# A change to a kernel

A Trainium2 kernel in raw Bass. Each change is traced through the code before it is run; then its result is given, and at the end why.

## The inputs

From the reference program:

~~~python
kernel_name = 'mk_vit_tower_d1_tok_img2048_r4_2ebb69'
~~~

The reference program's inputs, by name, type and shape:

~~~text
x: float32 [4, 1, 128, 128]
L0_tok_blocks: float32 [512, 64]
L0_attn_w_qkv: float32 [1536, 512]
L0_attn_w_proj: float32 [512, 512]
L0_attn_b_proj: float32 [512]
L0_ffn_up_weight: float32 [2048, 512]
L0_ffn_down_weight: float32 [512, 2048]
L0_ffn_up_scale: float32 [2048]
L0_ffn_down_scale: float32 [512]
L0_ffn_output_scale: float32 [1]
~~~

## The kernel

This version passes the check below. Parts that the changes do not touch are left out, as marked.

~~~python
import concourse.bass as bass
from concourse import mybir
from contextlib import ExitStack
P = 128
B, HW, K8 = 4, 128, 8
L = (HW // K8) ** 2
TOK = B * L
PIX = K8 * K8
C = 512
HD = 32
HID = 2048
CT = C // P
TT = TOK // P
TPB = L // P
ST = HID // P
CH = 4 * P
TPC = CH // P
NH = P // HD
G1 = P + NH
BIAS, ONE = 64, 96
XW = ONE + 2
HALF = 0.5
WARM = 5
LN_EPS = 1e-5
ATT_EPS = 1e-15
def vit_tower(nc, uf_t, uf_tok, blocks, blocks_t, w_qkv, w_proj, b_proj, w_up, w_down, up_scale, down_scale,
              out_scale, out):
    f32, f32r = mybir.dt.float32, mybir.dt.float32r
    ALU = mybir.AluOpType
    ACT = mybir.ActivationFunctionType
    with ExitStack() as ctx:
        def sb(name, shape, dt=f32):
            return ctx.enter_context(nc.sbuf_tensor(name, shape, dt))
        def early(*specs):
            with ExitStack() as short:
                return [short.enter_context(nc.sbuf_tensor(n, s, d)) for n, s, d in specs]
        def sem(name):
            return ctx.enter_context(nc.semaphore(name))
# ... lines 39 to 42 left out
        k_again, g_hi, g_lo, blk, uft, sq_junk = early(
            ("k_again", [P, 2, 4, C], f32), ("g_hi", [P, 2, C], f32r), ("g_lo", [P, 2, C], f32r),
            ("blk", [P, CT, PIX], f32), ("uft", [P, TT, PIX], f32), ("sq_junk", [P, TT, PIX], f32))
        _, _, kq_full = early(("k_too", [P, 2, 4, C], f32), ("g_too", [P, 4, C], f32), ("kq_full", [P, 2, C], f32))
        dn_raw = sb("dn_raw", [P, ST, C])
        q0_hi, q0_lo = early(("q0_hi", [P, CT, CH], f32r), ("q0_lo", [P, CT, CH], f32r))
        x2t1_hi, x2t1_lo = sb("x2t1_hi", [P, CT, CH], f32r), sb("x2t1_lo", [P, CT, CH], f32r)
# ... lines 50 to 52 left out
        u1, u2, ma, mb, xa, xa_hi, xa_lo = early(
            ("u1", [P, TOK], f32r), ("u2", [P, TOK], f32r), ("ma", [P, 2 * C], f32r), ("mb", [P, 2 * C], f32r),
            ("xa", [P, TT, XW], f32), ("xa_hi", [P, TT, XW], f32r), ("xa_lo", [P, TT, XW], f32r))
        x2 = sb("x2", [P, 2, C])
        up_sgn, dn_sgn = sb("up_sgn", [P, 2, CT, P], f32r), sb("dn_sgn", [P, 2, C], f32r)
# ... lines 58 to 62 left out
        at_lo = sb("at_lo", [P, 2, CT, P], f32r)
        h_sb = sb("h_sb", [P, TT, C])
        v_hi, v_lo = sb("v_hi", [P, CT, G1], f32r), sb("v_lo", [P, CT, G1], f32r)
        vk = sb("vk", [P, CT, G1])
        vk_hi, vk_lo = sb("vk_hi", [P, 2, CT, G1], f32r), sb("vk_lo", [P, 2, CT, G1], f32r)
        (bp_b,) = early(("bp_b", [P, C], f32))
        ds_b = sb("ds_b", [P, C])
        os_b = sb("os_b", [P, 1])
        us = sb("us", [P, ST])
        ident = sb("ident", [P, P])
        mean_w = sb("mean_w", [P, P])
        pick = sb("pick", [P, P])
        mask = sb("mask", [P, G1])
        sqb, sqa = sb("sqb", [P, CT]), sb("sqa", [P, TT])
        shift, sd0 = sb("shift", [P, 2]), sb("sd0", [P, 1])
        st1, mv1 = sb("st1", [P, TT, 6]), sb("mv1", [P, TT, 2])
        ve1, sd1, y1, t1, rs1, rr1, es1 = (sb(n, [P, TT]) for n in ("ve1", "sd1", "y1", "t1", "rs1", "rr1", "es1"))
        st2, mv2 = sb("st2", [P, TT, 6]), sb("mv2", [P, TT, 2])
        ve2, sd2, y2, t2, rs2 = (sb(n, [P, TT]) for n in ("ve2", "sd2", "y2", "t2", "rs2"))
        den, rden = sb("den", [P, 2, CT, NH]), sb("rden", [P, 2, CT, NH])
        ps = ctx.enter_context(nc.psum_tensor("ps", [P, 8, C], f32))
# ... lines 84 to 104 left out
            sem("m_done"), sem("m_hi"), sem("m_lo"), sem("m_dup"), sem("vh_done"), sem("vl_done"))
        kq_done, kq_hi, kq_lo = sem("kq_done"), sem("kq_hi"), sem("kq_lo")
        kq_copy, kq_plo = sem("kq_copy"), sem("kq_plo")
        g_done, gh_done, gl_done = sem("g_done"), sem("gh_done"), sem("gl_done")
        vk_done, vk_full, vkh_done, vkl_done = sem("vk_done"), sem("vk_full"), sem("vkh_done"), sem("vkl_done")
        out_done, att_done = sem("out_done"), sem("att_done")
        t_done, th_done, tl_done = sem("t_done"), sem("th_done"), sem("tl_done")
        wph_done, wpl_done = sem("wph_done"), sem("wpl_done")
        proj_done, h2_done, ve2_done, sd2_done, rs2_done, x2_done = (
            sem("proj_done"), sem("h2_done"), sem("ve2_done"), sem("sd2_done"), sem("rs2_done"), sem("x2_done"))
        upsgn_done, dnsgn_done, up_done, dn_done = sem("upsgn_done"), sem("dnsgn_done"), sem("up_done"), sem("dn_done")
        relu_done, hidh_done, hidl_done, acc_done, mul_done, fin_done = (
            sem("relu_done"), sem("hidh_done"), sem("hidl_done"), sem("acc_done"), sem("mul_done"), sem("fin_done"))
        fin_v = sem("fin_v")
        v_step = sem("v_step")
        order = [("kq", u) for u in range(4)] + [("M", 1), ("M", 2), ("kq", 4), ("kq", 5), ("G", 0), ("kq", 6), ("kq", 7),
                                                 ("G", 1), ("kq", 8), ("kq", 9), ("VK", 0), ("kq", 10), ("VK", 1)]
        order += [("kq", 11), ("kq", 12), ("out", 0), ("kq", 13), ("G", 2), ("out", 1), ("aT", 0), ("kq", 14),
                  ("kq", 15), ("G", 3), ("out", 2), ("VK", 2), ("aT", 1), ("out", 3), ("VK", 3), ("aT", 2),
                  ("proj", 0), ("aT", 3), ("proj", 1), ("ln", 0), ("proj", 2), ("xT", 0), ("ln", 1), ("proj", 3),
                  ("out", 4), ("xT", 1), ("ln", 2), ("out", 5), ("xT", 2), ("ln", 3), ("aT", 4), ("proj", 4),
                  ("xT", 3)]
        shared = [key for key in order if key[0] in ("G", "aT", "xT")]
        side = [[("ln", 4), ("aT", 5)], [("xT", 4)], []]
        for i in range(TPC + 1, TT):
            side += [[("proj", i), ("ln", i)], [("out", i + 1)] if i + 1 < TT else [], [("xT", i)]]
            side += [[("aT", i + 1)]] if i + 1 < TT else []
        ffn = [("up", 0), ("up", 1)] + [(kind, s + (kind == "up") * 2) for s in range(6) for kind in ("down", "up")]
        for step, more in zip(ffn, side):
            order += [step] + more
        turns = {key: n for n, key in enumerate([key for key in order if key[0] in ("aT", "xT")])}
        kq_bank = 3 * [0, 1, 2, 3] + [2, 3, 0, 1]
        def bank_of(kind, i):
            if (kind, i) in shared:
                return 4 + shared.index((kind, i)) % 2
            return 6 if kind == "aT" else 7
        def low_half_of(key):
            return (gl_done, key[1] + 1) if key[0] == "G" else (tl_done, turns[key] + 1)
        acc_bank = [[2, 3, 4, 5], [6, 7, 2, 3]]
        g_cols = [slice(g * P, (g + 1) * P) for g in range(CT)]
        x2t = [(x2t0_hi, x2t0_lo), (x2t1_hi, x2t1_lo)]
        three = [(0, 0), (0, 1), (1, 0)]
        qs, vs, gs, vks, wps, ats, xas, ks = (((q0_hi, q0_lo), (q1_hi, q1_lo)), (v_hi, v_lo), (g_hi, g_lo),
                                              (vk_hi, vk_lo), (wp_hi, wp_lo), (at_hi, at_lo), (xa_hi, xa_lo),
                                              (k_hi, k_lo))
        def is_k(u):
            return u < 4 or 8 <= u < 12
        def k_tile(u):
            return u if u < 4 else u - 4
        def out_banks(i):
            return 2 * (i % 2) if i < TPC + 2 else 6
        def proj_bank(i):
            return 6 + i % 2 if i <= TPC else 7
        def two_banks(first):
            return ps[:, first:first + 2, 0:2 * G1].rearrange("p a (g c) -> p a g c", g=2)
        block = ctx.enter_context(nc.Block())
        @block.sync
        def _(sp):
            w_v = w_qkv.rearrange("(t p) c -> p t c", p=P)
            sp.dma_start(blk[:], blocks.rearrange("(t p) j -> p t j", p=P)).then_inc(ld_blk, 16)
            sp.dma_start(bt[PIX:P, :], blocks_t).then_inc(ld_sq, 16)
            sp.dma_start(bt[0:PIX, :], blocks_t).then_inc(ld_bt, 16)
            for i, col in enumerate((C, 0, 2 * C)):
                for half in range(2):
                    rows = slice(2 * half, 2 * half + 2)
                    sp.dma_start(w_sb[:, rows, col:col + C], w_v[:, rows, col:col + C]).then_inc(ld_w[2 * i + half], 16)
                    if i == 0 and half == 0:
                        sp.dma_start(uf_raw[0:PIX, :], uf_t).then_inc(ld_uf, 16)
                        sp.dma_start(uf_raw[PIX:P, :], uf_t).then_inc(ld_uf, 16)
                if i == 0:
                    sp.dma_start(uft[:], uf_tok).then_inc(ld_uft, 16)
# ... lines 176 to 183 left out
            for i in range(4):
                cols = slice(i * HID // 4, (i + 1) * HID // 4)
                sp.dma_start(up_raw[:, :, cols], up_v[:, :, cols]).then_inc(ld_up[i], 16)
            sp.wait_ge(h_bias, TT)
            sp.dma_start(ds_b[:], down_scale.to_broadcast([P, C])).then_inc(ld_ds, 16)
            sp.wait_ge(vk_done, B)
# ... lines 190 to 193 left out
            out_v = out.rearrange("(t p) c -> p t c", p=P)
            for t in range(TPC):
                sp.wait_ge(fin_done, t + 1)
                sp.dma_start(out_v[:, t, :], h_sb[:, t, :]).then_inc(st_out, 16)
            for t, finished, count in ((4, fin_done, 5), (5, fin_done, 6), (6, fin_v, 1), (7, fin_v, 2)):
                sp.wait_ge(finished, count)
                sp.dma_start(out_v[:, t, :], h_sb[:, t, :]).then_inc(st_out, 16)
            sp.wait_ge(st_out, 16 * TT)
        @block.gpsimd
        def _(pool):
# ... lines 204 to 248 left out
            pool.wait_ge(ld_wp, 16)
            nc.gpsimd.tensor_scalar(wp_hi[:], wp_raw[:], 1.0, 0.0, ALU.mult, ALU.add).then_inc(wph_done, 1)
            pool.wait_ge(wph_done, 1)
            nc.gpsimd.tensor_tensor(wp_lo[:], wp_raw[:], wp_hi[:].bitcast(f32), ALU.subtract).then_inc(wpl_done, 1)
            pool.wait_ge(ld_bp, 16)
            def add_bias(tiles):
                for t in tiles:
                    pool.wait_ge(h_stat, t + 1)
                    nc.gpsimd.tensor_tensor(h_sb[:, t, :], h_sb[:, t, :], bp_b[:], ALU.add).then_inc(h_bias, 1)
# ... lines 258 to 274 left out
            pool.wait_ge(ld_os, 32)
            nc.gpsimd.tensor_scalar(ds_b[:], ds_b[:], os_b[:, 0:1], 0.0, ALU.mult, ALU.add).then_inc(ds_done, 1)
            for t in range(TPC + 2):
                pool.wait_ge(mul_done, t + 1)
                nc.gpsimd.tensor_tensor(h_sb[:, t, :], scaled[:, t % 2, :], h_sb[:, t, :], ALU.add).then_inc(fin_done, 1)
        @block.scalar
        def _(act):
# ... lines 282 to 294 left out
            def high_halves(a, b, cols, bank, done, count, hi, lo, dup):
                high_half(a, cols, bank, done, count, hi)
                duplicates(a, b, cols, bank, count, lo, dup)
            def high_half(a, cols, bank, done, count, hi):
                act.wait_ge(done, count)
                nc.scalar.activation(a[0:ONE + 1, cols], ps[0:ONE + 1, bank, :], ACT.Copy).then_inc(hi, 1)
            def duplicates(a, b, cols, bank, count, lo, dup):
                act.wait_ge(lo, count)
                nc.scalar.activation(b[BIAS:BIAS + 1, cols], ps[BIAS:BIAS + 1, bank, :], ACT.Copy).then_inc(dup, 1)
                nc.scalar.activation(a[PIX:P, cols], ps[0:PIX, bank, :], ACT.Copy).then_inc(dup, 1)
# ... lines 305 to 307 left out
            act.wait_ge(sqa_done, 1)
            for t in range(TT):
                act.wait_ge(h_done, t + 1)
                nc.scalar.activation(h_sb[:, t, :], ps[:, t % 3, :], ACT.Identity,
# ... lines 312 to 316 left out
            def sign_up(step, c):
                nc.scalar.activation(up_sgn[:, step % 2], up_raw[:, :, bass.ds(c * P, P)], ACT.Sign).then_inc(upsgn_done, 1)
            def sign_down(step, c):
                nc.scalar.activation(dn_sgn[:, step % 2], dn_raw[:, c, :], ACT.Sign).then_inc(dnsgn_done, 1)
            def relu(step, c, wait):
                act.wait_ge(up_done, wait)
                nc.scalar.activation(hid[:, step % 2, :], ps[:, step % 2, :], ACT.Relu,
                                     scale=us[:, bass.ds(c, 1)]).then_inc(relu_done, 1)
            for kind, i in order:
                if kind == "M" and i == 1:
                    duplicates(ma, mb, slice(C, 2 * C), 5, 2, m_lo, m_dup)
                elif kind == "M":
                    act.wait_ge(m_done, 3)
                    act.wait_ge(v_zero, 2)
                    nc.scalar.activation(v_hi[0:BIAS + 1, :, 0:P],
                                         ps[0:BIAS + 1, 6, :].rearrange("p (g c) -> p g c", g=CT),
                                         ACT.Copy).then_inc(vh_done, 1)
                elif kind == "kq":
                    act.wait_ge(kq_done, i + 1)
                    if is_k(i):
# ... lines 337 to 339 left out
                        dst = k_hi[:, t % 4, :]
                    else:
                        dst = qs[i // 8][0][:, i % 4, :]
                    nc.scalar.activation(dst, ps[:, kq_bank[i], :], ACT.Relu).then_inc(kq_hi, 1)
# ... lines 344 to 349 left out
                elif kind == "G":
# ... lines 351 to 353 left out
                    nc.scalar.activation(g_hi[0:XW, i % 2, :], ps[0:XW, bank_of("G", i), :],
                                         ACT.Copy).then_inc(gh_done, 1)
                elif kind == "VK":
                    act.wait_ge(vk_full, i + 1)
                    if i >= 2:
                        act.wait_ge(out_done, TPB * (i - 1))
                    nc.scalar.activation(vk_hi[:, i % 2], vk[:], ACT.Copy).then_inc(vkh_done, 1)
                elif kind in ("aT", "xT"):
                    n = turns[(kind, i)]
                    act.wait_ge(t_done, n + 1)
                    src = ps[:, bank_of(kind, i), :].rearrange("p (g c) -> p g c", g=CT)
                    if kind == "aT":
                        if i >= 2:
                            act.wait_ge(proj_done, i - 1)
                        dst = at_hi[:, i % 2]
                    else:
                        dst = x2t[i // TPC][0][:, :, (i % TPC) * P:(i % TPC + 1) * P]
                    nc.scalar.activation(dst, src, ACT.Copy).then_inc(th_done, 1)
                elif kind == "proj":
                    act.wait_ge(ve2_done, i + 1)
                    nc.scalar.activation(sd2[:, i:i + 1], ve2[:, i:i + 1], ACT.Sqrt).then_inc(sd2_done, 1)
                    if i == 3:
# ... lines 376 to 378 left out
                        sign_up(1, 1)
                        act.wait_ge(ld_os, 32)
                elif kind == "up":
                    relu(i, i, i + 1)
                    if i == 1:
                        act.wait_ge(ld_dn[0], 16)
                        sign_down(0, 0)
                        act.wait_ge(ld_up[1], 16)
                    if i == 6:
                        act.wait_ge(ld_up[2], 16)
                    sign_up(i + 2, i + 2)
                elif kind == "down":
                    if i >= 1:
                        act.wait_ge(dn_done, i)
                        act.wait_ge(ld_dn[1 if i < 5 else 2], 16)
                    sign_down(i + 1, i + 1)
            act.wait_ge(ld_up[3], 16)
            act.wait_ge(ld_dn[3], 16)
            for first, downs, pairs in ((0, 0, 3), (ST, ST - 1, 1)):
                with act.Fori(pairs, ST // 2 - 2) as pair:
                    for d in range(2):
                        s = 2 * pair + d
                        act.wait_ge(dn_done, s + downs)
                        sign_down(d + 1, s + 1)
                        relu(d, s + 2, s + (first + 3))
                        sign_up(d, s + 4)
                for d in range(2):
                    s = ST - 4 + d
                    act.wait_ge(dn_done, downs + s)
                    sign_down(d + 1, s + 1)
                    relu(d, s + 2, first + s + 3)
                    if first == 0:
                        sign_up(d, d)
                if first == 0:
                    for s in range(4):
                        down = ST - 2 + s
                        if s == 2:
                            act.wait_ge(acc_done, TPC)
                        else:
                            act.wait_ge(dn_done, down - (s == 3))
                        sign_down(down + 1, (down + 1) % ST)
                        relu(s, s, ST + s + 1)
                        sign_up(s, s + 2)
                else:
                    act.wait_ge(dn_done, 2 * ST - 3)
                    sign_down(1, ST - 1)
        @block.vector
        def _(dve):
            steps = [0]
            def chain(ins):
                steps[0] += 1
                ins.then_inc(v_step, 1)
                dve.wait_ge(v_step, steps[0])
            def rsqrt(y, t, ve, sd, rs):
                chain(nc.vector.reciprocal(y, sd))
                chain(nc.vector.tensor_tensor(t, y, y, ALU.mult))
                chain(nc.vector.tensor_tensor(t, t, ve, ALU.mult))
                chain(nc.vector.tensor_scalar(t, t, -0.5, 1.5, ALU.mult, ALU.add))
                return nc.vector.tensor_tensor(rs, y, t, ALU.mult)
            nc.vector.memset(u2[PIX:P, :].bitcast(f32), 0.0).then_inc(u2_zero, 1)
            dve.wait_ge(u2_zero, 1)
            nc.vector.memset(u2[BIAS:BIAS + 1, :].bitcast(f32), 1.0).then_inc(u2_set, 1)
            nc.vector.memset(u2[ONE:ONE + 1, :].bitcast(f32), 1.0).then_inc(u2_set, 1)
            dve.wait_ge(sqb_done, CT)
            dve.wait_ge(ba_zero, 1)
            for col in (BIAS, ONE):
                nc.vector.tensor_copy(ba[:, :, col], sqb[:]).then_inc(ba_sq, 1)
            dve.wait_ge(ld_bt, 16)
            nc.vector.tensor_scalar(bt[0:PIX, :], bt[0:PIX, :], -HALF, None, ALU.add).then_inc(bt_mid, 1)
            mean = [ps[:, 7, n * P:(n + 1) * P].unsqueeze(1).to_broadcast([P, CT, P]) for n in range(2)]
            dve.wait_ge(mean_done, 1)
            nc.vector.tensor_tensor(bc0[:], ba[:], mean[0], ALU.subtract).then_inc(bc0_done, 1)
            dve.wait_ge(ld_uf, 32)
            nc.vector.tensor_scalar(u1[:], uf_raw[:], -HALF, None, ALU.add).then_inc(u1_hi, 1)
            dve.wait_ge(mean_done, 2)
# ... lines 454 to 461 left out
            dve.wait_ge(uft_mid, 1)
            chain(nc.vector.scalar_tensor_tensor(sq_junk[:], uft[:], 1.0 / PIX, uft[:], op0=ALU.mult, op1=ALU.mult))
            nc.vector.reduce_sum(sqa[:], sq_junk[:], mybir.AxisListType.X).then_inc(sqa_done, 1)
            def m_low(i):
                dve.wait_ge(m_hi, i + 1)
                dve.wait_ge(mb_zero, 1)
                cols = slice(i * C, (i + 1) * C)
                nc.vector.tensor_tensor(mb[0:ONE + 1, cols], ps[0:ONE + 1, 4 + i, :], ma[0:ONE + 1, cols].bitcast(f32),
                                        ALU.subtract).then_inc(m_lo, 1)
            for t in range(TT):
                dve.wait_ge(h_out, t + 1)
                nc.vector.bn_stats(st1[:, t, :], h_sb[:, t, :]).then_inc(h_stat, 1)
            m_low(0)
            dve.wait_ge(h_stat, TT)
            for t in range(TT):
                last = nc.vector.bn_aggr(mv1[:, t, :], st1[:, t, :])
            chain(last)
            nc.vector.tensor_scalar(ve1[:], mv1[:, :, 1], LN_EPS, None, ALU.add).then_inc(ve1_done, 1)
            def features():
                dve.wait_ge(sd1_done, 1)
                dve.wait_ge(ve1_done, 1)
                chain(rsqrt(y1[:], t1[:], ve1[:], sd1[:], rs1[:]))
                chain(nc.vector.tensor_tensor(rr1[:], rs1[:], rs1[:], ALU.mult))
                dve.wait_ge(xa_zero, 1)
                nc.vector.tensor_tensor(xa[:, :, 0:PIX], uft[:], rr1[:].unsqueeze(2).to_broadcast([P, TT, PIX]),
                                        ALU.mult)
                nc.vector.tensor_copy(xa[:, :, BIAS], rr1[:])
                chain(nc.vector.tensor_copy(xa[:, :, ONE], rs1[:]))
                nc.vector.scalar_tensor_tensor(es1[:], ve1[:], ATT_EPS, rs1[:], op0=ALU.mult, op1=ALU.mult)
                chain(nc.vector.tensor_copy(xa_hi[:], xa[:]))
                nc.vector.tensor_tensor(xa_lo[:], xa[:], xa_hi[:].bitcast(f32), ALU.subtract).then_inc(xa_done, 1)
            def hidden(slot, relu_wait, hi_wait):
                dve.wait_ge(relu_done, relu_wait)
                nc.vector.tensor_copy(hid_hi[:, slot, :], hid[:, slot, :]).then_inc(hidh_done, 1)
                dve.wait_ge(hidh_done, hi_wait)
                nc.vector.tensor_tensor(hid_lo[:, slot, :], hid[:, slot, :], hid_hi[:, slot, :].bitcast(f32),
                                        ALU.subtract).then_inc(hidl_done, 1)
            def scale_sums(chunk, i):
                t = chunk * TPC + i
                dve.wait_ge(acc_done, t + 1)
                if t == 0:
                    dve.wait_ge(ds_done, 1)
                if t >= 2:
                    dve.wait_ge(fin_done, t - 1)
                nc.vector.tensor_tensor(scaled[:, i % 2, :], ps[:, acc_bank[chunk][i], :], ds_b[:],
                                        ALU.mult).then_inc(mul_done, 1)
            features()
            m_low(1)
            for kind, i in order:
                if kind == "M" and i == 2:
                    dve.wait_ge(vh_done, 1)
                    nc.vector.tensor_tensor(v_lo[0:BIAS + 1, :, 0:P],
                                            ps[0:BIAS + 1, 6, :].rearrange("p (g c) -> p g c", g=CT),
                                            v_hi[0:BIAS + 1, :, 0:P].bitcast(f32), ALU.subtract).then_inc(vl_done, 1)
                elif kind == "kq" and i < 8:
                    dve.wait_ge(kq_hi, i + 1)
                    if is_k(i):
                        t = k_tile(i)
                        dst, hi = k_lo[:, t % 4, :], k_hi[:, t % 4, :]
                    else:
                        hi, dst = (half[:, i % 4, :] for half in qs[i // 8])
                    nc.vector.scalar_tensor_tensor(dst, ps[:, i % 4, :], 0.0, hi.bitcast(f32), op0=ALU.max,
                                                   op1=ALU.subtract).then_inc(kq_lo, 1)
                elif kind == "G":
                    dve.wait_ge(gh_done, i + 1)
                    nc.vector.tensor_tensor(g_lo[0:XW, i % 2, :], ps[0:XW, bank_of("G", i), :],
                                            g_hi[0:XW, i % 2, :].bitcast(f32), ALU.subtract).then_inc(gl_done, 1)
                elif kind == "VK":
                    dve.wait_ge(vk_done, i + 1)
                    if i == 0:
                        dve.wait_ge(mask_set, 2 * NH)
                    else:
                        dve.wait_ge(vkl_done, i)
                    nc.vector.tensor_tensor(vk[:].rearrange("p (a g) c -> p a g c", a=2), two_banks(6),
                                            mask[:].unsqueeze(1).unsqueeze(1).to_broadcast([P, 2, 2, G1]),
                                            ALU.mult).then_inc(vk_full, 1)
                    if i < 2:
                        dve.wait_ge(vkh_done, i + 1)
                        nc.vector.tensor_tensor(vk_lo[:, i % 2], vk[:], vk_hi[:, i % 2].bitcast(f32),
                                                ALU.subtract).then_inc(vkl_done, 1)
                elif kind == "out":
                    dve.wait_ge(out_done, i + 1)
                    if i == 0:
                        dve.wait_ge(wpl_done, 1)
                    else:
                        dve.wait_ge(att_done, 2 * i)
                    o = two_banks(out_banks(i))
                    chain(nc.vector.tensor_scalar(den[:, i % 2].rearrange("p (a g) h -> p a g h", a=2), o[:, :, :, P:G1],
                                                  es1[:, i:i + 1], None, ALU.add))
                    chain(nc.vector.reciprocal(rden[:, i % 2], den[:, i % 2]))
                    if i >= 2:
                        dve.wait_ge(t_done, turns[("aT", i - 2)] + 1)
                    for a in range(2):
                        nc.vector.tensor_tensor(
                            att[:, i % 2, a * 2 * P:(a + 1) * 2 * P].rearrange("p (g h d) -> p g h d", g=2, h=NH),
                            o[:, a, :, 0:P].rearrange("p g (h d) -> p g h d", h=NH),
                            rden[:, i % 2, 2 * a:2 * a + 2, :].unsqueeze(3).to_broadcast([P, 2, NH, HD]),
                            ALU.mult).then_inc(att_done, 1)
                elif kind in ("aT", "xT"):
                    n = turns[(kind, i)]
                    dve.wait_ge(th_done, n + 1)
                    src = ps[:, bank_of(kind, i), :].rearrange("p (g c) -> p g c", g=CT)
                    if kind == "aT":
                        dst, hi = at_lo[:, i % 2], at_hi[:, i % 2]
                    else:
                        cols = slice((i % TPC) * P, (i % TPC + 1) * P)
                        dst, hi = x2t[i // TPC][1][:, :, cols], x2t[i // TPC][0][:, :, cols]
                    nc.vector.tensor_tensor(dst, src, hi.bitcast(f32), ALU.subtract).then_inc(tl_done, 1)
                elif kind == "proj":
                    dve.wait_ge(proj_done, i + 1)
                    dve.wait_ge(h_bias, i + 1)
                    nc.vector.tensor_tensor(h_sb[:, i, :], ps[:, proj_bank(i), :], h_sb[:, i, :],
                                            ALU.add).then_inc(h2_done, 1)
                    dve.wait_ge(h2_done, i + 1)
                    chain(nc.vector.bn_stats(st2[:, i, :], h_sb[:, i, :]))
                    chain(nc.vector.bn_aggr(mv2[:, i, :], st2[:, i, :]))
                    nc.vector.tensor_scalar(ve2[:, i:i + 1], mv2[:, i, 1:2], LN_EPS, None,
                                            ALU.add).then_inc(ve2_done, 1)
                elif kind == "ln":
                    dve.wait_ge(sd2_done, i + 1)
                    one = slice(i, i + 1)
                    rsqrt(y2[:, one], t2[:, one], ve2[:, one], sd2[:, one], rs2[:, one]).then_inc(rs2_done, 1)
                    dve.wait_ge(rs2_done, i + 1)
                    if i == 0:
                        dve.wait_ge(kq_done, 16)
                    if i >= 2:
                        dve.wait_ge(t_done, turns[("xT", i - 2)] + 1)
                    nc.vector.tensor_scalar(x2[:, i % 2, :], h_sb[:, i, :], mv2[:, i, 0:1], rs2[:, i:i + 1],
                                            ALU.subtract, ALU.mult).then_inc(x2_done, 1)
                elif kind == "up":
                    if i >= 2:
                        dve.wait_ge(dn_done, i - 1)
                    hidden(i % 2, i + 1, i + 1)
            for chunk, downs, pairs in ((0, 0, 3), (1, ST - 1, 1)):
                first = chunk * ST
                with dve.Fori(pairs, ST // 2 - 1) as pair:
                    for d in range(2):
                        s = 2 * pair + d
                        dve.wait_ge(dn_done, s + (downs + 1))
                        hidden(d, s + (first + 3), s + (first + 3))
                if chunk == 0:
                    for s in range(4):
                        if s == 1:
                            dve.wait_ge(acc_done, TPC)
                        else:
                            dve.wait_ge(dn_done, ST - 1 if s == 0 else ST + s - 2)
                        hidden(s % 2, ST + s + 1, ST + s + 1)
                        if s < 2:
                            scale_sums(0, 2 * s)
                            scale_sums(0, 2 * s + 1)
                else:
                    for i in range(TPC):
                        scale_sums(1, i)
                    for i in (2, 3):
                        t = TPC + i
                        dve.wait_ge(mul_done, t + 1)
                        nc.vector.tensor_tensor(h_sb[:, t, :], scaled[:, i % 2, :], h_sb[:, t, :],
                                                ALU.add).then_inc(fin_v, 1)
        @block.tensor
        def _(pe):
# ... lines 622 to 638 left out
            def centred(i):
                col = (C, 0, 2 * C)[i]
                for t in range(CT):
                    if t % 2 == 0:
                        pe.wait_ge(ld_w[2 * i + t // 2], 16)
                    last = mm(ps[:, 4 + i, :], bc[:, t, :], w_sb[:, t, col:col + C], start=(t == 0), stop=(t == CT - 1))
                last.then_inc(m_done, 1)
# ... lines 646 to 650 left out
            pe.wait_ge(u2_set, 2)
            for t in range(TT):
                if t >= 3:
                    pe.wait_ge(h_out, t - 2)
# ... lines 655 to 657 left out
            centred(1)
            def up(step, chunk, wait):
                pe.wait_ge(upsgn_done, wait)
                for t in range(CT):
                    for part in range(2):
                        last = mm(ps[:, step % 2, :], up_sgn[:, step % 2, t, :], x2t[chunk][part][:, t, :],
                                  start=(part == 0 and t == 0), stop=(part == 1 and t == CT - 1))
                last.then_inc(up_done, 1)
            def down(step, chunk, wait, begin=False, end=False):
                pe.wait_ge(dnsgn_done, wait)
                pe.wait_ge(hidl_done, wait)
                for i in range(TPC):
                    if begin and chunk == 1 and i == 2:
                        pe.wait_ge(mul_done, 1)
                    if begin and chunk == 1 and i == 3:
                        pe.wait_ge(mul_done, 2)
                    for part, half in enumerate((hid_hi, hid_lo)):
                        last = mm(ps[:, acc_bank[chunk][i], :], half[:, step % 2, i * P:(i + 1) * P],
                                  dn_sgn[:, step % 2, :], start=(begin and part == 0), stop=(end and part == 1))
                    if end:
                        last.then_inc(acc_done, 1)
                if not end:
                    last.then_inc(dn_done, 1)
            for kind, i in order:
                if kind == "M":
                    if i == 2:
                        centred(2)
                elif kind == "kq":
                    if i < 4:
                        pe.wait_ge(h_out, TT)
                    elif i < 12:
                        pe.wait_ge(kq_lo, i - 3)
                    elif i < 14:
                        pe.wait_ge(kq_copy, i - 9)
                    else:
                        pe.wait_ge(att_done, 2)
                    if i in (0, 4):
                        pe.wait_ge(m_dup, 2 if i == 0 else 4)
                    if is_k(i):
                        t = k_tile(i)
                        cols = slice(t * P, (t + 1) * P)
                        mm(ps[:, kq_bank[i], :], u1[:, cols], ma[:, 0:C], start=True, stop=False)
                        mm(ps[:, kq_bank[i], :], u2[:, cols], mb[:, 0:C], start=False, stop=True).then_inc(kq_done, 1)
                    else:
                        chans = slice(C + (i % 4) * P, C + (i % 4 + 1) * P)
                        chunk = i // 8
                        cols = slice(chunk * CH, (chunk + 1) * CH)
                        mm(ps[:, kq_bank[i], :], ma[:, chans], u1[:, cols], start=True, stop=False)
                        mm(ps[:, kq_bank[i], :], mb[:, chans], u2[:, cols], start=False, stop=True).then_inc(kq_done, 1)
                elif kind == "G":
                    n = shared.index((kind, i))
                    if i == 0:
                        pe.wait_ge(xa_done, 1)
                        pe.wait_ge(m_dup, 4)
                    if n >= 2:
                        pe.wait_ge(*low_half_of(shared[n - 2]))
                    pe.wait_ge(kq_lo if i < 2 else kq_plo, (2, 4, 2, 4)[i])
                    for n in range(TPB):
                        t = i * TPB + n
                        for j, (a, b) in enumerate(three):
                            last = mm(ps[0:XW, bank_of("G", i), :], xas[a][:, t, :], ks[b][:, t % 4, :],
                                      start=(n == 0 and j == 0), stop=(n == TPB - 1 and j == 2))
                    last.then_inc(g_done, 1)
                elif kind == "VK":
                    if i == 0:
                        pe.wait_ge(vl_done, 1)
                        pe.wait_ge(v_one, 1)
                        pe.wait_ge(bc_done, 1)
                    else:
                        pe.wait_ge(vk_full, i)
                    pe.wait_ge(gl_done, i + 1)
                    o = two_banks(6)
                    for g in range(CT):
                        for j, (a, b) in enumerate(three):
                            last = mm(o[:, g // 2, g % 2, :], gs[a][0:XW, i % 2, g_cols[g]], vs[b][0:XW, g, :],
                                      start=(j == 0), stop=(j == 2))
                    last.then_inc(vk_done, 1)
                elif kind == "out":
                    b_i = i // TPB
                    pe.wait_ge(vkl_done, b_i + 1)
                    if i == 0:
                        pe.wait_ge(kq_lo, 8)
                    elif i == TPC:
                        pe.wait_ge(kq_plo, 8)
                    if i < 3:
                        pe.wait_ge(kq_copy, (2, 6, 8)[i])
                    elif i < TPC + 2:
                        pe.wait_ge(att_done, 2 * (i - 1))
                    else:
                        pe.wait_ge(h2_done, i)
                        pe.wait_ge(tl_done, turns[("aT", i - 1)] + 1)
                    o = two_banks(out_banks(i))
                    for g in range(CT):
                        for j, (a, b) in enumerate(three):
                            last = mm(o[:, g // 2, g % 2, :], qs[i // TPC][a][:, g, (i % TPC) * P:(i % TPC + 1) * P],
                                      vks[b][:, b_i % 2, g, :], start=(j == 0), stop=(j == 2))
                    last.then_inc(out_done, 1)
                elif kind in ("aT", "xT"):
                    if (kind, i) in shared:
                        pe.wait_ge(*low_half_of(shared[shared.index((kind, i)) - 2]))
                    elif kind == "aT":
                        pe.wait_ge(h2_done, i)
                    elif i < TT - 1:
                        pe.wait_ge(att_done, 2 * (i + 2))
                    if kind == "aT":
                        pe.wait_ge(att_done, 2 * (i + 1))
                        pe.wait_ge(ident_set, 1)
                        src = att[:, i % 2, :]
                    else:
                        pe.wait_ge(x2_done, i + 1)
                        src = x2[:, i % 2, :]
                    for g in range(CT):
                        last = nc.tensor.transpose(ps[:, bank_of(kind, i), g_cols[g]], src[:, g_cols[g]], ident[:])
                    last.then_inc(t_done, 1)
                elif kind == "proj":
                    if i < 2:
                        pe.wait_ge(vk_full, B)
                        pe.wait_ge(wpl_done, 1)
                    elif i <= TPC:
                        pe.wait_ge(h2_done, i - 1)
                    else:
                        pe.wait_ge(tl_done, turns[("xT", i - 1)] + 1)
                    pe.wait_ge(tl_done, turns[("aT", i)] + 1)
                    for g in range(CT):
                        for j, (a, b) in enumerate(three):
                            last = mm(ps[:, proj_bank(i), :], ats[a][:, i % 2, g, :], wps[b][:, g, :],
                                      start=(g == 0 and j == 0), stop=(g == CT - 1 and j == 2))
                    last.then_inc(proj_done, 1)
                elif kind == "up":
                    if i < 2:
                        pe.wait_ge(att_done, 2 * (TPC + 1))
                        pe.wait_ge(tl_done, turns[("xT", TPC - 1)] + 1)
                    else:
                        pe.wait_ge(relu_done, i - 1)
                    up(i, 0, i + 1)
                elif kind == "down":
                    if i == 0:
                        pe.wait_ge(att_done, 2 * (TPC + 2))
                    down(i, 0, i + 1, begin=(i == 0))
            for chunk, pairs in ((0, 3), (1, 1)):
                first = chunk * ST
                with pe.Fori(pairs, ST // 2 - 1) as pair:
                    for d in range(2):
                        s = 2 * pair + d
                        down(d, chunk, s + (first + 1))
                        pe.wait_ge(relu_done, s + (first + 1))
                        up(d, chunk, s + (first + 3))
                if chunk == 0:
                    pe.wait_ge(tl_done, len(turns))
                    for n in range(4):
                        step = ST - 2 + n
                        down(step, step // ST, step + 1, begin=(step == ST), end=(step == ST - 1))
                        pe.wait_ge(relu_done, ST + n - 1)
                        up(n, 1, ST + n + 1)
                else:
                    down(0, 1, 2 * ST - 1)
                    down(1, 1, 2 * ST, end=True)
def kernel(x, L0_tok_blocks, L0_attn_w_qkv, L0_attn_w_proj, L0_attn_b_proj, L0_ffn_up_weight, L0_ffn_down_weight,
           L0_ffn_up_scale, L0_ffn_down_scale, L0_ffn_output_scale):
# ... lines 817 to 822 left out
    uf_t = patches.transpose(2, 4, 0, 1, 3).reshape(PIX, TOK)
    uf_tok = patches.transpose(0, 1, 3, 2, 4).reshape(TT, P, PIX).transpose(1, 0, 2)
    arrays = {
        "uf_t": uf_t,
# ... lines 827 to 833 left out
        "w_down": np.asarray(L0_ffn_down_weight).T,
        "up_scale": np.asarray(L0_ffn_up_scale).reshape(ST, P).T,
        "down_scale": np.asarray(L0_ffn_down_scale).reshape(1, C),
        "out_scale": np.asarray(L0_ffn_output_scale).reshape(1, 1),
# ... lines 838 to 840 left out
    ins = [nc.dram_tensor(k, v.shape, mybir.dt.float32, kind="ExternalInput").ap() for k, v in arrays.items()]
    out = nc.dram_tensor("out", (TOK, C), mybir.dt.float32, kind="ExternalOutput").ap()
    vit_tower(nc, *ins, out)
    r = run_bass_kernel_spmd(nc, [arrays], core_ids=[0])
    return np.asarray(r.results[0]["out"]).reshape(B, L, C)
~~~

## The check

Each version is built for the chip and then run in the instruction-level simulator with its race detector on. The run must end, and the outputs must be finite and agree with the reference within bounds. A version can fail by a data race, a semaphore race, a deadlock, NaN or inf, wrong values, a read of memory that it has not written, or a refusal by the build. The simulator fills memory that was never written with NaN and refuses most reads of bytes that still belong to an earlier tile.

## Change 1, to the kernel above

~~~diff
--- before.py
+++ after.py
@@ -120,16 +120,15 @@
         order = [("kq", u) for u in range(4)] + [("M", 1), ("M", 2), ("kq", 4), ("kq", 5), ("G", 0), ("kq", 6), ("kq", 7),
                                                  ("G", 1), ("kq", 8), ("kq", 9), ("VK", 0), ("kq", 10), ("VK", 1)]
         order += [("kq", 11), ("kq", 12), ("out", 0), ("kq", 13), ("G", 2), ("out", 1), ("aT", 0), ("kq", 14),
-                  ("kq", 15), ("G", 3), ("out", 2), ("VK", 2), ("aT", 1), ("out", 3), ("VK", 3), ("aT", 2),
-                  ("proj", 0), ("aT", 3), ("proj", 1), ("ln", 0), ("proj", 2), ("xT", 0), ("ln", 1), ("proj", 3),
-                  ("out", 4), ("xT", 1), ("ln", 2), ("out", 5), ("xT", 2), ("ln", 3), ("aT", 4), ("proj", 4),
-                  ("xT", 3)]
+                  ("kq", 15), ("G", 3), ("aT", 1), ("out", 2), ("VK", 2), ("out", 3), ("aT", 2), ("proj", 0),
+                  ("VK", 3), ("ln", 0), ("proj", 1), ("aT", 3), ("xT", 0), ("ln", 1), ("proj", 2), ("ln", 2),
+                  ("proj", 3), ("xT", 1), ("ln", 3), ("xT", 2), ("out", 4), ("xT", 3)]
         shared = [key for key in order if key[0] in ("G", "aT", "xT")]
-        side = [[("ln", 4), ("aT", 5)], [("xT", 4)], []]
-        for i in range(TPC + 1, TT):
+        side = [[], [("aT", 4)]]
+        for i in range(TPC, TT):
             side += [[("proj", i), ("ln", i)], [("out", i + 1)] if i + 1 < TT else [], [("xT", i)]]
-            side += [[("aT", i + 1)]] if i + 1 < TT else []
-        ffn = [("up", 0), ("up", 1)] + [(kind, s + (kind == "up") * 2) for s in range(6) for kind in ("down", "up")]
+            side += [[("aT", i + 1)] if i + 1 < TT else []]
+        ffn = [("up", 0), ("up", 1)] + [(kind, s + (kind == "up") * 2) for s in range(8) for kind in ("down", "up")]
         for step, more in zip(ffn, side):
             order += [step] + more
         turns = {key: n for n, key in enumerate([key for key in order if key[0] in ("aT", "xT")])}
@@ -152,9 +151,11 @@
         def k_tile(u):
             return u if u < 4 else u - 4
         def out_banks(i):
-            return 2 * (i % 2) if i < TPC + 2 else 6
+            return 2 * (i % 2) if i <= TPC else 6
+        def vk_banks(i):
+            return 6 if i < B - 1 else 0
         def proj_bank(i):
-            return 6 + i % 2 if i <= TPC else 7
+            return 6 + i % 2 if i < TPC else 7
         def two_banks(first):
             return ps[:, first:first + 2, 0:2 * G1].rearrange("p a (g c) -> p a g c", g=2)
         block = ctx.enter_context(nc.Block())
@@ -394,7 +395,7 @@
                     sign_down(i + 1, i + 1)
             act.wait_ge(ld_up[3], 16)
             act.wait_ge(ld_dn[3], 16)
-            for first, downs, pairs in ((0, 0, 3), (ST, ST - 1, 1)):
+            for first, downs, pairs in ((0, 0, 4), (ST, ST - 1, 1)):
                 with act.Fori(pairs, ST // 2 - 2) as pair:
                     for d in range(2):
                         s = 2 * pair + d
@@ -431,8 +432,11 @@
                 dve.wait_ge(v_step, steps[0])
             def rsqrt(y, t, ve, sd, rs):
                 chain(nc.vector.reciprocal(y, sd))
-                chain(nc.vector.tensor_tensor(t, y, y, ALU.mult))
-                chain(nc.vector.tensor_tensor(t, t, ve, ALU.mult))
+                if ve.shape[1] == 1:
+                    chain(nc.vector.scalar_tensor_tensor(t, y, ve, y, op0=ALU.mult, op1=ALU.mult))
+                else:
+                    chain(nc.vector.tensor_tensor(t, y, y, ALU.mult))
+                    chain(nc.vector.tensor_tensor(t, t, ve, ALU.mult))
                 chain(nc.vector.tensor_scalar(t, t, -0.5, 1.5, ALU.mult, ALU.add))
                 return nc.vector.tensor_tensor(rs, y, t, ALU.mult)
             nc.vector.memset(u2[PIX:P, :].bitcast(f32), 0.0).then_inc(u2_zero, 1)
@@ -532,7 +536,7 @@
                         dve.wait_ge(mask_set, 2 * NH)
                     else:
                         dve.wait_ge(vkl_done, i)
-                    nc.vector.tensor_tensor(vk[:].rearrange("p (a g) c -> p a g c", a=2), two_banks(6),
+                    nc.vector.tensor_tensor(vk[:].rearrange("p (a g) c -> p a g c", a=2), two_banks(vk_banks(i)),
                                             mask[:].unsqueeze(1).unsqueeze(1).to_broadcast([P, 2, 2, G1]),
                                             ALU.mult).then_inc(vk_full, 1)
                     if i < 2:
@@ -592,7 +596,7 @@
                     if i >= 2:
                         dve.wait_ge(dn_done, i - 1)
                     hidden(i % 2, i + 1, i + 1)
-            for chunk, downs, pairs in ((0, 0, 3), (1, ST - 1, 1)):
+            for chunk, downs, pairs in ((0, 0, 4), (1, ST - 1, 1)):
                 first = chunk * ST
                 with dve.Fori(pairs, ST // 2 - 1) as pair:
                     for d in range(2):
@@ -725,8 +729,10 @@
                         pe.wait_ge(bc_done, 1)
                     else:
                         pe.wait_ge(vk_full, i)
+                    if i == B - 1:
+                        pe.wait_ge(att_done, 2 * (TPC - 1))
                     pe.wait_ge(gl_done, i + 1)
-                    o = two_banks(6)
+                    o = two_banks(vk_banks(i))
                     for g in range(CT):
                         for j, (a, b) in enumerate(three):
                             last = mm(o[:, g // 2, g % 2, :], gs[a][0:XW, i % 2, g_cols[g]], vs[b][0:XW, g, :],
@@ -741,8 +747,10 @@
                         pe.wait_ge(kq_plo, 8)
                     if i < 3:
                         pe.wait_ge(kq_copy, (2, 6, 8)[i])
-                    elif i < TPC + 2:
-                        pe.wait_ge(att_done, 2 * (i - 1))
+                    elif i == 3:
+                        pe.wait_ge(att_done, 4)
+                    elif i == TPC:
+                        pe.wait_ge(vk_full, B)
                     else:
                         pe.wait_ge(h2_done, i)
                         pe.wait_ge(tl_done, turns[("aT", i - 1)] + 1)
@@ -771,10 +779,10 @@
                     last.then_inc(t_done, 1)
                 elif kind == "proj":
                     if i < 2:
-                        pe.wait_ge(vk_full, B)
+                        pe.wait_ge(vk_full, B - 1)
                         pe.wait_ge(wpl_done, 1)
                     elif i <= TPC:
-                        pe.wait_ge(h2_done, i - 1)
+                        pe.wait_ge(h2_done, i if i == TPC else i - 1)
                     else:
                         pe.wait_ge(tl_done, turns[("xT", i - 1)] + 1)
                     pe.wait_ge(tl_done, turns[("aT", i)] + 1)
@@ -792,9 +800,9 @@
                     up(i, 0, i + 1)
                 elif kind == "down":
                     if i == 0:
-                        pe.wait_ge(att_done, 2 * (TPC + 2))
+                        pe.wait_ge(att_done, 2 * TPC)
                     down(i, 0, i + 1, begin=(i == 0))
-            for chunk, pairs in ((0, 3), (1, 1)):
+            for chunk, pairs in ((0, 4), (1, 1)):
                 first = chunk * ST
                 with pe.Fori(pairs, ST // 2 - 1) as pair:
                     for d in range(2):
~~~

### Trace

1. Inventory in diff order.
 - `order`, `side`, `ffn`: the schedule of all engines. It sets `shared` (banks 4/5), `turns`, and the number of unrolled up/down steps.
 - `out_banks`: out4 stays in 0,1; out5 moves to 6,7.
 - `vk_banks`: VK3 uses banks 0,1.
 - `proj_bank`: proj4 moves to 7.
 - ACT, DVE and PE loops: start pair 3 becomes 4.
 - `rsqrt`: a fused `scalar_tensor_tensor` for width 1.
 - VK on DVE and PE: the new bank, plus a wait on `att_done`.
 - out waits: out3 `att_done` 4; out4 `vk_full` 4; out5 to out7 take the else branch.
 - proj waits: `vk_full` 3; `h2_done` 4 for proj4.
 - down0: `att_done` 8.

2. Schedule by hand, with TT=8, TPB=2, TPC=4, ST=16. After G3: aT1, out2, VK2, out3, aT2, proj0, VK3, ln0, proj1, aT3, xT0, ln1, proj2, ln2, proj3, xT1, ln3, xT2, out4, xT3. `side` has 2+4·4=18 entries and `ffn` has 2+16=18, so `zip` drops nothing. The tail is up0; up1,aT4; down0,proj4,ln4; up2,out5; down1,xT4; up3,aT5; and so on to up7,aT7; down6,proj7,ln7; up8; down7,xT7; up9. Every out, aT, proj, ln and xT from 0 to 7 occurs once.

3. Shared banks: G0(4) G1(5) G2(4) aT0(5) G3(4) aT1(5) aT2(4) aT3(5) xT0(4) xT1(5) xT2(4) xT3(5). Turns: aT0–3 are 0–3, xT0–3 are 4–7, aT4=8, xT4=9, aT5=10, up to xT7=15. aT1 waits `tl_done` 1, aT2 `gl_done` 4, xT0 `tl_done` 3, xT3 `tl_done` 6; each names the previous user of its bank.

4. Does VK3 overwrite out2 in banks 0,1? It waits `pe.wait_ge(att_done, 2 * (TPC - 1))` = 6, which out2's second divide posts. Its reader uses `two_banks(vk_banks(i))` = banks 0,1, so writer and reader agree. out4 then reuses 0,1 after `vk_full` 4, the VK3 evacuation, and up0 and up1 follow `att_done` 10, the out4 evacuation. Closed by those three counts.

5. Is weakening proj0 to `vk_full` 3 safe? Banks 6,7 now last hold VK2, whose evacuation posts 3. proj0 takes 6 and proj1 takes 7; VK3 is elsewhere. proj2 waits `h2_done` 1 (bank 6), proj3 waits 2 (bank 7).

6. Can the new position of VK3 deadlock? ACT at aT2 waits `proj_done` 1. PE issues aT2 and then proj0, which asks `tl_done` 1 and `vk_full` 3, neither needing ACT's aT2. proj0 completes; ACT writes `at_hi`, DVE finishes aT2, then proj0. VK3 on PE needs `vk_full` 3, `att_done` 6 and `gl_done` 4, all earlier. DVE's VK3 also needs `vkl_done` 3, after ACT's VK2. ACT's VK3 needs `out_done` 4, issued before it on PE.
 One piece is hidden: DVE's proj0 needs `h_bias` 1 before VK3, and Pool's calls of `add_bias` sit in left-out lines. A Pool order that handled VK3 before the first bias would stall; the printed lines do not show one.

7. The remaining first part. aT3 on ACT waits `proj_done` 2, and proj1 precedes it everywhere. ln2 waits `t_done` 5 (xT0 read `x2` slot 0), ln3 waits 6 (xT1). out4 on DVE waits `t_done` 3 for `att` slot 0, and `vkl_done` 3 covers `vk` slot 0. `vk_hi` slot 1 is rewritten after `out_done` 4, when out2 and out3 have read it. `x2` over `u1` keeps the `kq_done` 16 wait.

8. Accumulators: down0 writes banks 2–5 after only `att_done` 8. Banks 2,3 were out3's, which posts 8. Banks 4,5 held xT2 and xT3; up0 earlier on PE waited `tl_done` `turns[("xT", 3)] + 1` = 8. The Trainium skill's TensorE page says matmuls start and complete in program order, and the wait precedes down0 on that queue. Safe.

9. Banks 6 and 7 beside the FFN.
 - aT4 (6): `h2_done` 4 covers proj2.
 - proj4 (7): `h2_done` 4 covers proj3; `tl_done` 9 covers its operand.
 - out5 (6,7): `h2_done` 5 and `tl_done` 9 cover proj4 and aT4.
 - xT4 (7): `att_done` 12 covers out5. aT5 (6): `att_done` 12 too.
 - proj5 (7): `tl_done` 10 covers xT4.
 - Middle trip, out6: `h2_done` 6, `tl_done` 11; xT5 waits 14.
 - Last: xT6 waits `att_done` 16; proj7 waits `tl_done` 14. xT7 has no bank wait, but `x2_done` 8 comes from DVE after proj7's `h2_done` 8, which read bank 7.

10. `att` and `at` slots in the tail: out5 waits `t_done` 4 (aT3), out6 waits 9 (aT4). ACT's aT4 waits `proj_done` 3 and aT7 waits 6. `x2t1` overlays `q0`; its first write, xT4, follows out3 on PE through `t_done` 10. x2 slot 0 in ln4 waits `t_done` 7 (xT2).

11. Loop hand-over. The unrolled part ends with down7 and up9. PE loops pair 4 to 6: s=8 does down wait 9, `relu_done` 9, up wait 11; the last s=13 waits 14 and 16. DVE at s=8: `dn_done` 9, hidden 11. ACT at s=8: `sign_down(1, 9)`, relu 10 waiting `up_done` 11, `sign_up(0, 12)`; its last unrolled calls were chunks 8 and 11. Continuous; all three constants changed together. Afterwards `tl_done` 16 equals `len(turns)`.

12. Weight loads: `sign_up` 8–11 follow `ld_up[2]`, whose columns are 1024–1535, so chunks 8–11 are covered. `sign_down` of chunks 7 and 8 now runs under `ld_dn[2]` instead of `ld_dn[3]`. The split of `dn_raw` is in left-out lines; four equal quarters, as for `up_raw`, would put chunk 8 in piece 2. No printed line contradicts that.

13. Is the fused rsqrt legal and equal? It forms (y·ve)·y, the same product up to rounding. `ve2[:, one]` is a [P,1] fp32 operand, which the skill's VectorE page allows as a scalar. All operands start at partition 0. `y` is chained; `ve2` is ordered through `ve2_done`, ACT's Sqrt and `sd2_done`. `features()` passes width 8 and keeps the old path.

14. Forecast: no fault follows from the printed lines. The riskiest new access is VK3 in banks 0,1, closed by `att_done` 6 before it and `vk_full` 4 behind it. Remaining doubt sits with the hidden Pool order and the hidden `ld_dn` split. A pass is expected.

Verdict before the run: it passes the check (chance of passing: 82 in 100).

### Result

The version passed the check.

## Why change 1 passed

A near version deadlocked:

~~~text
DeadlockException: Deadlock detected!
simulate(): machine quiescent with 29 timeline(s) still parked — deadlock:
  core 0 I-1067: parked on SemWait { wait: SyncWait { sync_type: semaphore, id: 201, ant_name: Some("relu_done"), wait_mode: sem_ge_reg, wait_value: None, wait_reg: Some("DVE_tmp_1064") }, receive_overhead_ns: 7 }
  core 0 I-1905: parked on SemWait { wait: SyncWait { sync_type: semaphore, id: 203, ant_name: Some("hidl_done"), wait_mode: sem_ge_reg, wait_value: None, wait_reg: Some("PE_tmp_1901") }, receive_overhead_ns: 29 }
[cut]
~~~

From that version to this one:

~~~diff
--- before.py
+++ after.py
@@ -128,5 +128,5 @@
         for i in range(TPC, TT):
             side += [[("proj", i), ("ln", i)], [("out", i + 1)] if i + 1 < TT else [], [("xT", i)]]
-            side += [[("aT", i + 1)]] if i + 1 < TT else []
+            side += [[("aT", i + 1)] if i + 1 < TT else []]
         ffn = [("up", 0), ("up", 1)] + [(kind, s + (kind == "up") * 2) for s in range(8) for kind in ("down", "up")]
         for step, more in zip(ffn, side):
~~~

The easiest place to break is the join between the unrolled FFN schedule and the loops. The rule comes from the code: `for step, more in zip(ffn, side)` stops at the shorter list, while the loops, now started at pair 4, assume the unrolled part ended with `("down", 7), ("up", 9)`. Here `ffn` has 2 + 16 = 18 entries. `side += [[("aT", i + 1)] if i + 1 < TT else []]` adds an entry for i = 7 too, so `side` has 2 + 4·4 = 18.

The near version's line adds no entry for i = 7, giving 17. `("up", 9)` is then lost for every engine.

Counting the near version on from there: PE enters at s = 8 with nine ups done, runs `down` and one `up`, so `up_done` reaches 10. At s = 9 its `down` wants `hidl_done` 10, but only 9 were posted. DVE wants `relu_done` 11 and has 9. ACT wants `up_done` 11 before its next relu. None can move.

The message names the first two waits, DVE on `relu_done` and PE on `hidl_done`. Their register values are not printed, so the counts and ACT's wait are read from the code.

On a chip. No chip run of this version is shown, and a pass in the simulator leaves that open.

The trace in hindsight. The forecast was right. Step 2 decided it with "so `zip` drops nothing", recounted as 18 against 18; step 11 showed that the loops resume at s = 8 as the unrolled part leaves off. Steps 6 and 12 left doubts in omitted lines: Pool's order of `add_bias` and the split behind `ld_dn`. Step 12's four equal quarters were a guess. The pass settles that neither failed in the simulator, though not how those lines read. Steps 7 and 10 also took the `x2` and `x2t1` overlays from the order of allocation, with no printed addresses.

To carry over. When a schedule is built by `zip` of two lists and loops continue from its end, count both lists, including the last iteration's conditional entry, and check that the final step is the one the loops' start and semaphore counts assume.
